# A change to a kernel

A Trainium2 kernel in raw Bass. Each change is traced through the code before it is run; then its result is given, and at the end why.

## The inputs

From the reference program:

~~~python
kernel_name = 'mk_adj_ffn_d1_adj_r2_e4a65a'
~~~

The reference program's inputs, by name, type and shape:

~~~text
x: float32 [4096, 128]
adj: float32 [4096, 4096]
L0_gnn_x2: float32 [4096, 128]
L0_gnn_eps1: float32 [1]
L0_gnn_eps2: float32 [1]
L0_gnn_W1: float32 [3, 128, 128]
L0_gnn_b1: float32 [3, 128]
L0_gnn_W2: float32 [3, 128, 128]
L0_gnn_b2: float32 [3, 128]
L0_gnn_Wm: float32 [128, 256]
L0_gnn_bm: float32 [128]
L0_ffn_Wg: float32 [8, 128]
L0_ffn_bg: float32 [8]
L0_ffn_W1: float32 [8, 512, 128]
L0_ffn_b1: float32 [8, 512]
L0_ffn_W2: float32 [8, 128, 512]
L0_ffn_b2: float32 [8, 128]
~~~

## The kernel

This version passes the check below. Parts that the changes do not touch are left out, as marked.

~~~python
from contextlib import ExitStack
import concourse.bass as bass
from concourse import mybir
P = 128
N = 4096
D = 128
NB = 512
BLOCKS = N // NB
KT = N // P
JT = NB // P
E = 8
TOP = 2
HID = 512
HC = HID // P
LAYERS = 3
EPS = 1e-5
KC = 2
NC = KT // KC
# ... lines 19 to 21 left out
TS = 256
TA = TS // P
GROUP_BLOCKS = (6, 2)
CAP = tuple(n * NB for n in GROUP_BLOCKS)
STRIDE = tuple(c + TS for c in CAP)
TILES = tuple((TOP * c // TS + E - 1 + 1) // 2 * 2 for c in CAP)
# ... lines 28 to 34 stand in the diff
U32 = mybir.dt.uint32
I32 = mybir.dt.int32
ALU = mybir.AluOpType
ACT = mybir.ActivationFunctionType
AX = mybir.AxisListType
C_EPS, C_CONV_B, C_BM, C_BG = 0, 2, 8, 9
C_ALL = 10
CHAIN = {0: ["h0"], 2: ["layer1"], 5: ["layer2"], 8: ["layer3"], 11: ["merge"], 13: ["rows"], 14: ["norm_a"],
         15: ["norm_b"], 17: ["normT"], 19: ["gates"], 21: ["top_a"], 22: ["top_b"], 24: ["rank"], 26: ["close"]}
LAST_CHAIN = {0: ["h0"], 1: ["layer1"], 2: ["layer2"], 3: ["layer3"], 4: ["merge"], 5: ["rows"], 6: ["norm_a", "norm_b"],
# ... lines 45 to 51 stand in the diff
    turns = []
    for t in range(KT):
        split = [t + AHEAD] if t + AHEAD < KT or b < BLOCKS - 1 else []
        stages = [x for x in CHAIN.get(t, []) if b > 0 and (x != "close" or b == GROUP_BLOCKS[0])]
# ... lines 56 to 62 stand in the diff
        def sem(name):
            return ctx.enter_context(nc.semaphore(name))
        Wsh = sb("Wsh", [P, 2 * HID], F32R)
        Wsl = sb("Wsl", [P, 2 * HID], F32R)
        raw = sb("raw", [P, RAW, KC * NB])
# ... lines 68 to 70 left out
        lh = sb("lh", [P, 2, NB], F32R)
        ll = sb("ll", [P, 2, NB], F32R)
        lnr = sb("lnr", [P, NB])
        KEEP = NB + 2 * TOP * JT
        keep = sb("keep", [P, KEEP])
# ... lines 76 to 82 stand in the diff
        th = sb("th", [P, 2, NB])
        tHh = sb("tHh", [P, 2, 2, NB], F32R)
        tHl = sb("tHl", [P, 2, 2, NB], F32R)
# ... lines 86 to 92 stand in the diff
        wgh = sb("wgh", [P, E], F32R)
        wgl = sb("wgl", [P, E], F32R)
        zero = sb("zero", [P, P])
        ident = sb("ident", [P, P])
        ones = sb("ones", [P, P])
# ... lines 98 to 106 left out
        topf = sb("topf", [P, JT, TOP])
        prob = sb("prob", [P, 3, JT])
        chose = sb("chose", [P, TOP, JT * E])
# ... lines 110 to 113 left out
        picked = sb("picked", [P, TOP, JT * E])
        slots = sb("slots", [P, TOP * JT], U32)
        MT = CAP[0] // TS
# ... lines 117 to 127 left out
        beyond = sb("beyond", [P, 2, GROUP_BLOCKS[0] * TOP * JT * E])
        rowf = sb("rowf", [P, GROUP_BLOCKS[0], TOP * JT])
        resrow = sb("resrow", [P, BLOCKS, TOP * JT], U32)
        with nc.sbuf_tensor("Xh", [P, KT, 2 * D], F32R) as Xh, nc.sbuf_tensor("Xl", [P, KT, 2 * D], F32R) as Xl:
            pass
        gathered = sb("gathered", [P, BLOCKS, TOP * JT, D])
        kept = sb("kept", [P, BLOCKS, KEEP])
        acc = [ctx.enter_context(nc.psum_tensor(f"acc{i}", [P, NB], F32)) for i in range(2)]
        lay = [ctx.enter_context(nc.psum_tensor(f"lay{i}", [P, NB], F32)) for i in range(2)]
        upP = [ctx.enter_context(nc.psum_tensor(f"up{i}", [P, NB], F32)) for i in range(2)]
        tin = ctx.enter_context(nc.psum_tensor("tin", [P, NB], F32))
        ty = ctx.enter_context(nc.psum_tensor("ty", [P, NB], F32))
        def f(ap):
            return ap.bitcast(F32)
        def rows(ap):
            return ap.rearrange("p (j d) -> p j d", j=JT)
        def by_expert(ap):
            return ap.rearrange("p (j e) -> p j e", e=E)
        keep_p = keep[:, NB:NB + TOP * JT].rearrange("p (i j) -> p i j", i=TOP)
        keep_slot = keep[:, NB + TOP * JT:KEEP]
        sums = [upP, acc]
# ... lines 149 to 157 stand in the diff
        adj_hi, adj_lo, gnn_done, acc_done = sem("adj_hi"), sem("adj_lo"), sem("gnn_done"), sem("acc_done")
        h_hi, h_split, lay_done = sem("h_hi"), sem("h_split"), sem("lay_done")
        merge_psum, merge_sb, merge_rows = sem("merge_psum"), sem("merge_sb"), sem("merge_rows")
        xn_done, ln_step, sd_done = sem("xn_done"), sem("ln_step"), sem("sd_done")
        ln_rstd, ln_done = sem("ln_rstd"), sem("ln_done")
        lnT_psum, xT_hi, xT_lo = sem("lnT_psum"), sem("xT_hi"), sem("xT_lo")
        gates_psum, gates_sb, gates_rows = sem("gates_psum"), sem("gates_sb"), sem("gates_rows")
        top_step, diff_done, exp_done = sem("top_step"), sem("diff_done"), sem("exp_done")
        chosen_done, ranks, rank_step, slots_done = sem("chosen_done"), sem("ranks"), sem("rank_step"), sem("slots_done")
        scatters, scattered, table_step, tables = sem("scatters"), sem("scattered"), sem("table_step"), sem("tables")
        rows_in = [sem(f"rows_in{i}") for i in range(WR)]
        weights_in = [sem(f"weights_in{i}") for i in range(WR)]
# ... lines 170 to 175 stand in the diff
        sum_step, summed = sem("sum_step"), sem("summed")
        locate_step, located = sem("locate_step"), sem("located")
        out_dma = sem("out_dma")
        LN_STEPS, TOP_STEPS, RANK_STEPS = 8, 5, 3
        def wait(eng, s, value):
            if not isinstance(value, int) or value > 0:
                eng.wait_ge(s, value)
        def at_block(t, j):
            return t[j] if isinstance(j, int) else t[bass.ds(j, 1)].rearrange("o p n -> (o p) n")
        def bodies(eng, body):
            body(0, 0, plan(0))
            body(1, 1, plan(1))
            with eng.Fori(1, GROUP_BLOCKS[0] // 2) as k:
                for par in range(2):
                    body(2 * k + par, par, plan(2))
            for b in range(GROUP_BLOCKS[0], BLOCKS + 1):
                body(b, b % 2, plan(b))
        def tile_turn(i, returned, turned, main, former):
            def has(k):
                return not isinstance(i, int) or 0 <= i + k < ALL_TILES
            if has(-2):
                returned(i - 2)
            if has(1):
                turned(i + 1)
            if has(0):
# ... lines 201 to 206 stand in the diff
            lo, hi = FIRST_TILE[1], ALL_TILES
            for i in range(lo, lo + 2):
                turn(i, i % WR)
            with eng.Fori(0, (hi - lo) // WR - 1) as k:
                for u in range(WR):
                    turn(WR * k + (lo + 2 + u), (lo + 2 + u) % WR)
            for i in range(hi - 2, hi + 2):
                turn(i, i % WR)
        block = ctx.enter_context(nc.Block())
        @block.sync
        def _(sp):
            def load_x(q):
                if q >= 2:
                    sp.wait_ge(x_lo, q - 1)
                    sp.wait_ge(x2_lo, q - 1)
                sp.dma_start(th[:, q % 2, :], x[q]).then_inc(x_in[q % 2], 16)
                sp.dma_start(rawx2[:, q % 2, :], x2[q]).then_inc(x2_in[q % 2], 16)
            def load_adj(b, c):
                wait(sp, adj_lo, KT * b + KC * (c - RAW) + KC)
                sp.dma_start(raw[:, c % RAW, :], adj[b, c] if isinstance(b, int) else
                             adj[bass.ds(b, 1), c].rearrange("o p n -> (o p) n")).then_inc(raw_in[c % RAW], 16)
            def tile_rows(base):
                return base.rearrange("(p a) d -> p (a d)", a=TA)
            def load_rows(i, slot, g):
                at = sp.value_load(tab[g][0:1, 0, i_of(i, g)], min_val=0, max_val=E * STRIDE[g] - TS)
                wait(sp, t_turned, i - WR + 1)
                sp.dma_start(xr[:, slot, :], tile_rows(xs[g][bass.ds(at, TS), :])).then_inc(rows_in[slot], 16)
# ... lines 234 to 240 stand in the diff
                    else bass.ds(i - FIRST_TILE[g], 1)
            def store_rows(i, slot, g):
                sp.wait_ge(t_out, i + 1)
                k = i - FIRST_TILE[g]
                dst = ys[g][k * TS:k * TS + TS, :] if isinstance(i, int) else ys[g][bass.ds(k * TS, TS), :]
                sp.dma_start(tile_rows(dst), tyr[:, slot % 2, :]).then_inc(t_stored[slot % 2], 16)
            def group_ready(g):
                sp.wait_ge(tables, g + 1)
                sp.wait_ge(scattered, 16 * TOP * JT * (GROUP_BLOCKS[0] if g == 0 else BLOCKS))
                sp.wait_ge(zero_out, 16 * E * (g + 1))
            def tiles(i, slot):
                if not isinstance(i, int) or i + 2 < ALL_TILES:
                    if isinstance(i, int) and i + 2 == FIRST_TILE[1]:
                        group_ready(1)
                    load_rows(i + 2, (slot + 2) % WR, group(i + 2))
                    load_weights(i + 2, (slot + 2) % WR, group(i + 2))
                if not isinstance(i, int) or i >= 2:
                    store_rows(i - 2, (slot - 2) % WR, group(i - 2))
            load_x(0)
            for c in range(2):
                load_adj(0, c)
# ... lines 262 to 267 stand in the diff
                    load_x(2 + (c - 2) // 2)
            for c in range(RAW):
                load_adj(1, c)
            def body(b, par, turns):
                if isinstance(b, int) and b == 0:
                    return
                for t, (g, _, stages, tile) in enumerate(turns):
                    if g is not None and g % KC == 0 and g // KC + RAW < NC:
                        load_adj(b, g // KC + RAW)
                    elif g is not None and g % KC == 0 and (not isinstance(b, int) or b < BLOCKS - 1):
                        load_adj(b + 1, g // KC + RAW - NC)
                    if t == 2:
                        wait(sp, xn_done, b - 1)
# ... lines 281 to 287 stand in the diff
                    if tile is not None:
                        tiles(tile, tile % WR)
                    if g == 28 or (g is None and "close" in stages):
                        sp.wait_ge(slots_done, b)
                        sp.dma_start(at_block(keepd, b - 1), keep[:, :]).then_inc(keep_out, 16)
            bodies(sp, body)
            last_tiles(sp, tiles)
            for j in range(BLOCKS):
                sp.wait_ge(summed, j + 1)
                sp.dma_start(out[j], kept[:, j, 0:NB]).then_inc(out_dma, 16)
            sp.wait_ge(out_dma, 16 * BLOCKS)
        @block.gpsimd
        def _(pool):
# ... lines 301 to 321 left out
            counting(steps_of[:, :, :], [[0, E], [TS, MT]])
            counting(tilei[:, :], [[1, TILES[0]]])
            def x2_low(q):
                pool.wait_ge(x_hi, 2 * q + 1)
                nc.gpsimd.tensor_tensor(Xl[:, JT * q:JT * q + JT, D:2 * D], rows(rawx2[:, q % 2, :]),
                                        f(Xh[:, JT * q:JT * q + JT, D:2 * D]), ALU.subtract).then_inc(x2_lo, 1)
            def x_low(q):
# ... lines 329 to 359 stand in the diff
                    at = pool.value_load(ends_at[g][0:1, e:e + 1], min_val=0, max_val=E * STRIDE[g] - TS)
# ... lines 361 to 371 stand in the diff
                pool.wait_ge(located, g + 1)
                first = g * GROUP_BLOCKS[0]
                for j in range(first, first + GROUP_BLOCKS[g]):
                    for i in range(TOP * JT):
                        pool.indirect_dma_start(
# ... lines 377 to 409 stand in the diff
        def _(pe):
            def three(ps, wh, wl, ih, il, start, stop):
                pe.matmul(ps, wh, ih, start=start, stop=False)
                pe.matmul(ps, wh, il, start=False, stop=False)
                return pe.matmul(ps, wl, ih, start=False, stop=stop)
            def gnn(b, par, s):
                if isinstance(b, int) and b == 0 and s % 4 == 0:
                    pe.wait_ge(x_lo, s // 4 + 1)
                    pe.wait_ge(x2_lo, s // 4 + 1)
                pe.wait_ge(adj_lo, KT * b + s + 1)
                for half in range(2):
                    if s == 0 and not (isinstance(b, int) and b < 2):
                        pe.wait_ge(h_split, 8 * (b - 2) + half + 1)
                    at = slice(half * D, half * D + D)
                    last = three(sums[par][half][:, :], Xh[:, s, at], Xl[:, s, at], Ah[:, s % RING, :],
                                 Al[:, s % RING, :], s == 0, s == KT - 1)
                    if s == KT - 1 and half == 0:
                        last.then_inc(acc_done, 1)
                last.then_inc(gnn_done, 1)
            def turn_rows(dst, src):
                for t in range(JT):
                    at = slice(t * P, t * P + P)
                    last = pe.transpose(dst[:, at], src[:, at], ident[:, :])
                return last
            def stage(name, j):
                if name.startswith("layer"):
                    l = int(name[5:])
                    for half in range(2):
                        pe.wait_ge(h_split, 8 * j + 2 * (l - 1) + half + 1)
                        at = slice((half * LAYERS + l - 1) * D, (half * LAYERS + l) * D)
                        three(lay[half][:, :], Wsh[:, at], Wsl[:, at], lh[:, half, :], ll[:, half, :], True, True)\
                            .then_inc(lay_done, 1)
                elif name == "merge":
                    for half in range(2):
                        pe.wait_ge(h_split, 8 * j + 6 + half + 1)
                        at = slice((2 * LAYERS + half) * D, (2 * LAYERS + half + 1) * D)
                        last = three(lay[0][:, :], Wsh[:, at], Wsl[:, at], lh[:, half, :], ll[:, half, :],
# ... lines 447 to 451 left out
                elif name == "normT":
                    pe.wait_ge(ln_done, BLOCKS + j + 1)
                    turn_rows(lay[0], lnr).then_inc(lnT_psum, 1)
                elif name == "gates":
                    pe.wait_ge(xT_lo, j + 1)
                    three(lay[1][0:E, :], wgh[:, :], wgl[:, :], xTh[:, :], xTl[:, :], True, True)\
# ... lines 458 to 464 left out
                elif name == "rank":
                    pe.wait_ge(chosen_done, j + 1)
                    pe.matmul(lay[1][:, 0:(JT + 1) * E], earlier[:, :], chosen[:, :], start=True, stop=False)
                    for t in range(JT):
                        m = JT - t
                        src = chosen[:, t * E:t * E + E].rearrange("p (o e) -> p o e", o=1).to_broadcast([P, m, E])
                        last = pe.matmul(lay[1][:, (t + 1) * E:(JT + 1) * E].rearrange("p (o e) -> p o e", e=E),
                                         ones[:, :], src, start=False, stop=(t == JT - 1))
                    last.then_inc(ranks, 1)
            def turn_tile(i, slot):
                pe.wait_ge(rows_in[slot], 16 * of_ring(i, slot))
                wait(pe, t_xlo, i)
                for a in range(TA):
# ... lines 478 to 503 stand in the diff
                pe.wait_ge(t_y, i + 1)
                for a in range(TA):
                    last = pe.transpose(ty[:, TS + a * P:TS + a * P + P], tyT[:, slot % 2, a * P:a * P + P], ident[:, :])
                last.then_inc(t_rows, 1)
            def tiles(i, slot):
                tile_turn(i, lambda k: return_tile(k, (slot - 2) % WR), lambda k: turn_tile(k, (slot + 1) % WR),
                          lambda k: up_tile(k, slot), lambda k: down_tile(k, (slot - 1) % WR))
            def body(b, par, turns):
                if isinstance(b, int) and b == 1:
                    pe.wait_ge(w_lo, 1)
                    pe.wait_ge(small_split, 3)
                for g, _, stages, tile in turns:
                    for name in stages:
# ... lines 517 to 520 left out
                    if g is not None:
                        gnn(b, par, g)
                    if tile is not None:
                        tiles(tile, tile % WR)
# ... lines 525 to 528 left out
        def _(act):
            def high(dst, src):
                return nc.scalar.activation(dst, src, ACT.Copy)
            def adj_high(b, k):
                c, slot = k // KC, (k // KC) % RAW
                act.wait_ge(raw_in[slot], 16 * (NC // RAW * b + c // RAW + 1))
                wait(act, gnn_done, KT * b + k - RING + 1)
                high(Ah[:, k % RING, :], raw[:, slot, (k % KC) * NB:(k % KC + 1) * NB]).then_inc(adj_hi, 1)
            def x_high(q, part):
                at = slice(JT * q, JT * q + JT)
                if part == 0:
                    act.wait_ge(x2_in[q % 2], 16 * (q // 2 + 1))
                    high(Xh[:, at, D:2 * D], rows(rawx2[:, q % 2, :])).then_inc(x_hi, 1)
                    act.wait_ge(ln_step, LN_STEPS * q + 4)
                    act.activation(nrm[:, 1, :], nrm[:, 0, :], ACT.Sqrt).then_inc(sd_done, 1)
# ... lines 544 to 558 stand in the diff
                    for half in range(2):
                        if half == 0:
                            act.wait_ge(acc_done, j + 1)
                        else:
                            act.wait_ge(gnn_done, KT * j + KT)
                        nc.scalar.activation(lh[:, half, :], sums[par][half][:, :], ACT.Copy,
                                             scale=eps1p[:, half:half + 1]).then_inc(h_hi, 1)
                elif name.startswith("layer"):
                    l = int(name[5:])
                    for half in range(2):
                        act.wait_ge(lay_done, 6 * j + 2 * (l - 1) + half + 1)
                        bias = smallS[:, C_CONV_B + half * LAYERS + l - 1:C_CONV_B + half * LAYERS + l]
                        nc.scalar.activation(hbuf[:, half, :], lay[half][:, :], ACT.Relu, bias=bias)
                        nc.scalar.activation(lh[:, half, :], lay[half][:, :], ACT.Relu, bias=bias)\
                            .then_inc(h_hi, 1)
                elif name == "merge":
                    act.wait_ge(merge_psum, j + 1)
                    nc.scalar.activation(hbuf[:, 0, :], lay[0][:, :], ACT.Identity,
                                         bias=smallS[:, C_BM:C_BM + 1]).then_inc(merge_sb, 1)
                elif name == "norm_b":
                    act.wait_ge(ln_step, LN_STEPS * (BLOCKS + j) + 4)
                    act.activation(nrm[:, 1, :], nrm[:, 0, :], ACT.Sqrt).then_inc(sd_done, 1)
                elif name == "normT":
                    act.wait_ge(lnT_psum, j + 1)
                    wait(act, gates_psum, j)
                    high(xTh[:, :], lay[0][:, :]).then_inc(xT_hi, 1)
                elif name == "gates":
                    act.wait_ge(gates_psum, j + 1)
                    nc.scalar.activation(hbuf[0:E, 1, :], lay[1][0:E, :], ACT.Identity,
                                         bias=smallS[0:E, C_BG:C_BG + 1]).then_inc(gates_sb, 1)
                elif name == "top_b":
                    act.wait_ge(diff_done, j + 1)
                    nc.scalar.activation(prob[:, 1, :], prob[:, 0, :], ACT.Exp).then_inc(exp_done, 1)
            def turned_tile(i, slot):
# ... lines 593 to 598 stand in the diff
                    act.wait_ge(t_up, 2 * i + pair + 1)
# ... lines 600 to 612 stand in the diff
            def body(b, par, turns):
                first = isinstance(b, int) and b == 0
                for g, split, stages, tile in turns:
                    for name in stages:
                        stage(name, b - 1, 1 - par)
                    if tile == 0:
                        turned_tile(0, 0)
                    for k in split:
                        adj_high(b, k)
# ... lines 622 to 629 stand in the diff
                adj_high(0, k)
            for part in range(2):
                x_high(0, part)
            adj_high(0, AHEAD - 1)
            act.wait_ge(small_in, 32)
            high(wgh[:, :], wgS[:, :]).then_inc(small_split, 1)
# ... lines 636 to 638 left out
        def _(dve):
            def low(dst, src, hi):
                return nc.vector.tensor_tensor(dst, src, f(hi), ALU.subtract)
            def adj_low(b, k):
                dve.wait_ge(adj_hi, KT * b + k + 1)
                low(Al[:, k % RING, :], raw[:, (k // KC) % RAW, (k % KC) * NB:(k % KC + 1) * NB],
                    Ah[:, k % RING, :]).then_inc(adj_lo, 1)
            def variance(use, src):
                base = LN_STEPS * use
                for t in range(JT):
                    last = nc.vector.bn_stats(stats[:, t, :], src[:, t * D:t * D + D])
# ... lines 650 to 652 left out
                nc.vector.tensor_tensor(mom[:, 1, :], stats[:, :, 1], stats[:, :, 4], ALU.subtract)
# ... lines 654 to 657 left out
                nc.vector.tensor_scalar(mom[:, 4, :], mom[:, 2, :], 1.0 / D, EPS, ALU.mult, ALU.add)\
# ... lines 659 to 662 left out
            def normalise(use, dst, src):
# ... lines 664 to 675 left out
                for t in range(JT):
                    at = slice(t * D, t * D + D)
                    last = nc.vector.tensor_scalar(dst[:, at], src[:, at], mean[:, t:t + 1], nrm[:, 5, t:t + 1],
                                                   ALU.subtract, ALU.mult)
                last.then_inc(ln_done, 1)
            def x_prepare(q, part):
                at = slice(JT * q, JT * q + JT)
                if part == 0:
                    dve.wait_ge(x_in[q % 2], 16 * (q // 2 + 1))
                    variance(q, th[:, q % 2, :])
                elif part == 1:
                    normalise(q, th[:, q % 2, :], th[:, q % 2, :])
                else:
                    dve.wait_ge(x_hi, 2 * q + 2)
                    low(Xl[:, at, 0:D], rows(th[:, q % 2, :]), Xh[:, at, 0:D]).then_inc(x_lo, 1)
            def stage(name, j, par):
                if name == "h0":
                    for half in range(2):
                        dve.wait_ge(h_hi, 8 * j + half + 1)
                        nc.vector.scalar_tensor_tensor(out=ll[:, half, :], in0=sums[par][half][:, :],
                                                       scalar=eps1p[:, half:half + 1], in1=f(lh[:, half, :]),
                                                       op0=ALU.mult, op1=ALU.subtract).then_inc(h_split, 1)
# ... lines 698 to 702 left out
                elif name == "rows":
                    dve.wait_ge(merge_rows, j + 1)
                    dve.wait_ge(xres_in, 16 * j + 16)
                    wait(dve, keep_out, 16 * j)
                    nc.vector.tensor_tensor(keep[:, 0:NB], lay[1][:, :], xres[:, :], ALU.add).then_inc(xn_done, 1)
                elif name == "norm_a":
                    dve.wait_ge(xn_done, j + 1)
                    variance(BLOCKS + j, keep)
                elif name == "norm_b":
                    wait(dve, scattered, 16 * TOP * JT * j)
                    normalise(BLOCKS + j, lnr, keep)
# ... lines 714 to 716 left out
                elif name == "top_a":
# ... lines 718 to 725 left out
                    nc.vector.tensor_tensor(prob[:, 0, :], top[:, :, 1], top[:, :, 0], ALU.subtract)\
# ... lines 727 to 732 left out
                elif name == "top_b":
# ... lines 734 to 738 left out
                    for i in range(TOP):
# ... lines 740 to 746 left out
                elif name == "rank":
# ... lines 748 to 754 left out
                    for i in range(TOP):
# ... lines 756 to 762 left out
                    nc.vector.tensor_copy(slots[:, :], keep_slot).then_inc(slots_done, 1)
                elif name == "close":
                    close(0 if j < GROUP_BLOCKS[0] else 1)
            table_steps = [0]
            def close(g):
# ... lines 768 to 779 left out
                then(nc.vector.tensor_tensor(tokens, nextslot[:, :], bases[g][:, :], ALU.subtract))
# ... lines 781 to 787 left out
                nc.vector.tensor_tensor(tokens, ends, tiles_of, ALU.subtract)
                then(nc.vector.tensor_tensor(ge, tilei[:, 0:n].rearrange("p (i o) -> p i o", o=1)
                                             .to_broadcast([1, n, E]), wide(ends[0:1], [1, n, E]), ALU.is_ge))
                nc.vector.scalar_tensor_tensor(out=shifts, in0=tokens, scalar=float(TS), in1=bases[g][:, :],
                                               op0=ALU.mult, op1=ALU.subtract)
                then(nc.vector.tensor_tensor(ge_tiles, ge, wide(tiles_of[0:1], [1, n, E]), ALU.mult))
                nc.vector.tensor_copy(moved[g][:, 0:1], shifts[:, 0:1])
                nc.vector.tensor_tensor(moved[g][:, 1:E], shifts[:, 1:E], shifts[:, 0:E - 1], ALU.subtract)
# ... lines 796 to 799 left out
                then(nc.vector.tensor_tensor(each(3), tilei[:, 0:n], each(1), ALU.subtract))
                then(nc.vector.tensor_scalar(each(5), each(3), float(TS), None, ALU.mult))
                then(nc.vector.tensor_tensor(each(6), each(4), each(5), ALU.add))
                nc.vector.tensor_tensor(tab[g][:, 0, :], each(6), each(2), ALU.mult)
                nc.vector.tensor_tensor(tab[g][:, 1, :], each(0), each(2), ALU.mult).then_inc(tables, 1)
# ... lines 805 to 810 stand in the diff
                    dve.wait_ge(t_relu, 2 * i + pair + 1)
# ... lines 812 to 817 stand in the diff
                dve.wait_ge(t_rows, i + 1)
                nc.vector.tensor_copy(tyr[:, par, :], ty[:, TS:2 * TS]).then_inc(t_out, 1)
            def tiles(i, slot):
                tile_turn(i, lambda k: return_tile(k, (slot - 2) % WR), lambda k: turned_tile(k, (slot + 1) % WR),
                          lambda k: split_tile(k, slot), lambda k: None)
            def locate(g):
                dve.wait_ge(kept_in[g], 16 * GROUP_BLOCKS[g])
                first, n = g * GROUP_BLOCKS[0], GROUP_BLOCKS[g]
                def of_block(i, j):
                    return by_expert(beyond[:, i, j * TOP * JT * E:(j + 1) * TOP * JT * E])
                def wide(ap):
                    return ap.rearrange("p (o e) -> p o e", o=1).to_broadcast([P, TOP * JT, E])
                def slot(j):
                    return kept[:, first + j, NB + TOP * JT:KEEP]
                for j in range(n):
                    last = nc.vector.tensor_tensor(of_block(0, j), slot(j).rearrange("p (i o) -> p i o", o=1)
                                                   .to_broadcast([P, TOP * JT, E]), wide(bases[g][:, :]), ALU.is_ge)
# ... lines 835 to 844 left out
                for j in range(n):
                    last = nc.vector.tensor_tensor(resrow[:, first + j, :], rowf[:, j, :], slot(j), ALU.add)
                last.then_inc(located, 1)
            def sum_up(j):
                dve.wait_ge(gather_in[j], 16 * TOP * JT)
                for i in range(TOP):
                    for t in range(JT):
                        at = slice(t * D, t * D + D)
                        last = nc.vector.scalar_tensor_tensor(
                            out=kept[:, j, at], in0=gathered[:, j, i * JT + t, :],
                            scalar=kept[:, j, NB + i * JT + t:NB + i * JT + t + 1], in1=kept[:, j, at],
# ... lines 856 to 858 left out
                        dve.wait_ge(sum_step, j + 1)
                last.then_inc(summed, 1)
            def body(b, par, turns):
                for g, split, stages, tile in turns:
                    for name in stages:
# ... lines 864 to 870 stand in the diff
                    if isinstance(b, int) and b == 0 and g % 4 < 2 and g // 4 + 1 < BLOCKS:
                        x_prepare(g // 4 + 1, g % 4)
                    if tile is not None:
                        tiles(tile, tile % WR)
            for k in range(AHEAD - 1):
                adj_low(0, k)
            for part in range(3):
                x_prepare(0, part)
# ... lines 879 to 889 left out
            for j in range(BLOCKS):
                sum_up(j)
def kernel(x, adj, L0_gnn_x2, L0_gnn_eps1, L0_gnn_eps2, L0_gnn_W1, L0_gnn_b1, L0_gnn_W2, L0_gnn_b2, L0_gnn_Wm,
           L0_gnn_bm, L0_ffn_Wg, L0_ffn_bg, L0_ffn_W1, L0_ffn_b1, L0_ffn_W2, L0_ffn_b2):
    import numpy as np
    import concourse.bacc as bacc
    from concourse.bass_utils import run_bass_kernel_spmd
    def row_blocks(a):
        return np.ascontiguousarray(np.asarray(a).reshape(BLOCKS, JT, P, D).transpose(0, 2, 1, 3)).reshape(BLOCKS, P, NB)
    adj_l = np.asarray(adj).reshape(BLOCKS, NB, NC, KC, P).transpose(0, 2, 4, 3, 1)
    adj_l = np.ascontiguousarray(adj_l).reshape(BLOCKS, NC, P, KC * NB)
    wm = np.asarray(L0_gnn_Wm)
    wsm = np.concatenate([np.asarray(w)[i].T for w in (L0_gnn_W1, L0_gnn_W2) for i in range(LAYERS)]
                         + [wm[:, 0:D].T, wm[:, D:2 * D].T], axis=1)
    w1 = np.asarray(L0_ffn_W1).transpose(0, 2, 1)
    w2 = np.asarray(L0_ffn_W2).reshape(E, D, HC, P).transpose(0, 3, 2, 1).reshape(E, P, HC * D)
    bset = np.zeros((E, P, BS), np.float32)
    bset[:, :, 0:HC] = np.asarray(L0_ffn_b1).reshape(E, HC, P).transpose(0, 2, 1)
    bset[:, :, HC] = np.asarray(L0_ffn_b2)
    small = np.zeros((P, C_ALL), np.float32)
    small[:, C_EPS] = np.asarray(L0_gnn_eps1)[0]
    small[:, C_EPS + 1] = np.asarray(L0_gnn_eps2)[0]
    small[:, C_CONV_B:C_CONV_B + LAYERS] = np.asarray(L0_gnn_b1).T
    small[:, C_CONV_B + LAYERS:C_CONV_B + 2 * LAYERS] = np.asarray(L0_gnn_b2).T
    small[:, C_BM] = np.asarray(L0_gnn_bm)
# ... lines 915 to 931 stand in the diff
~~~

## The check

Each version is built for the chip and then run in the instruction-level simulator with its race detector on. The run must end, and the outputs must be finite and agree with the reference within bounds. A version can fail by a data race, a semaphore race, a deadlock, NaN or inf, wrong values, a read of memory that it has not written, or a refusal by the build. The simulator fills memory that was never written with NaN and refuses most reads of bytes that still belong to an earlier tile.

## Change 1, to the kernel above

~~~diff
--- before.py
+++ after.py
@@ -28,7 +28,7 @@
 FIRST_TILE = (0, TILES[0])
 ALL_TILES = sum(TILES)
 WR = 4
-WS = 4 * HID
+WS = 2 * HID
 BS = 8
 F32 = mybir.dt.float32
 F32R = mybir.dt.float32r
@@ -45,7 +45,8 @@
               7: ["normT"], 8: ["gates"], 9: ["top_a"], 10: ["top_b"], 11: ["rank"], 12: ["close"]}
 IN_BODY_7 = 12
 FIRST_STEP = 7
-SPLIT_W = {0: {12: 0, 20: 1, 28: 2}, 1: {4 * i: 3 + i for i in range(E - 2)}}
+SPLIT_W = 12
+POOL_TILES = IN_BODY_7 + 12
 def plan(b):
     if b == BLOCKS:
         return [(None, [], LAST_CHAIN.get(t, []), IN_BODY_7 + t) for t in range(TILES[0] - IN_BODY_7)]
@@ -56,7 +57,7 @@
         before, after = ((t + u - FIRST_STEP) * IN_BODY_7 // (KT - FIRST_STEP) for u in range(2))
         turns.append((t, split, stages, before if b == BLOCKS - 1 and before >= 0 and after > before else None))
     return turns
-def gnn_mixture(nc, adj, x, x2, wsm, wraw, wg, small, bset, out, wset, keepd, xs, ys):
+def gnn_mixture(nc, adj, x, x2, wsm, wraw, wg, small, out, keepd, xs, ys):
     with ExitStack() as ctx:
         def sb(name, shape, dt=F32):
             return ctx.enter_context(nc.sbuf_tensor(name, shape, dt))
@@ -76,7 +77,8 @@
         xres = sb("xres", [P, NB])
         xTh = sb("xTh", [P, NB], F32R)
         xTl = sb("xTl", [P, NB], F32R)
-        wbuf = sb("wbuf", [P, WR, WS + BS], F32R)
+        wbuf = sb("wbuf", [P, WR, WS + BS])
+        wsplit = [sb(f"wsplit{m}", [P, 2, 2, HID], F32R) for m in range(2)]
         xr = sb("xr", [P, WR, TS])
         tTh = sb("tTh", [P, 2, TS], F32R)
         tTl = sb("tTl", [P, 2, TS], F32R)
@@ -86,7 +88,7 @@
         tyT = sb("tyT", [P, 2, TS])
         tyr = sb("tyr", [P, 2, TS])
         rawx2 = sb("rawx2", [P, 2, NB])
-        stage_w = sb("stage_w", [P, 2, 2 * HID])
+        stage_w = sb("stage_w", [P, 2 * HID])
         smallS = sb("smallS", [P, C_ALL])
         eps1p = sb("eps1p", [P, 2])
         wgS = sb("wgS", [P, E])
@@ -149,9 +151,8 @@
         small_in = sem("small_in")
         x_in = [sem(f"x_in{i}") for i in range(2)]
         x2_in = [sem(f"x2_in{i}") for i in range(2)]
-        w_in = [sem(f"w_in{i}") for i in range(2)]
         raw_in = [sem(f"raw_in{i}") for i in range(RAW)]
-        xres_in, wset_out, zero_out, keep_out = sem("xres_in"), sem("wset_out"), sem("zero_out"), sem("keep_out")
+        xres_in, w_in, zero_out, keep_out = sem("xres_in"), sem("w_in"), sem("zero_out"), sem("keep_out")
         ends_known = sem("ends_known")
         const_step, consts, small_split = sem("const_step"), sem("consts"), sem("small_split")
         x_hi, x_lo, x2_lo, w_hi, w_lo = sem("x_hi"), sem("x_lo"), sem("x2_lo"), sem("w_hi"), sem("w_lo")
@@ -170,6 +171,8 @@
         t_turned, t_xhi, t_xlo, t_up, t_relu = sem("t_turned"), sem("t_xhi"), sem("t_xlo"), sem("t_up"), sem("t_relu")
         t_hi, t_lo, t_down, t_y, t_rows = sem("t_hi"), sem("t_lo"), sem("t_down"), sem("t_y"), sem("t_rows")
         t_out = sem("t_out")
+        t_whi, t_wlo_pool, t_wlo_dve = ([sem(f"t_w{m}{part}") for m in ("up", "down")]
+                                        for part in ("hi", "lo_pool", "lo_dve"))
         t_stored = [sem(f"t_stored{i}") for i in range(2)]
         kept_in = [sem(f"kept_in{i}") for i in range(2)]
         gather_in = [sem(f"gather_in{i}") for i in range(BLOCKS)]
@@ -201,6 +204,20 @@
                 main(i)
             if has(-1):
                 former(i - 1)
+        def weights_low(eng, m, i, slot):
+            eng.wait_ge(t_whi[m], i + 1)
+            eng.tensor_tensor(wsplit[m][:, slot % 2, 1, :], wbuf[:, slot, m * HID:(m + 1) * HID],
+                              f(wsplit[m][:, slot % 2, 0, :]), ALU.subtract)\
+                .then_inc(t_wlo_pool[m] if by_pool(i) else t_wlo_dve[m], 1)
+        def wait_weights(eng, m, i):
+            if by_pool(i):
+                eng.wait_ge(t_wlo_pool[m], i + 1)
+            else:
+                eng.wait_ge(t_wlo_dve[m], i + 1 - POOL_TILES)
+        def of_ring(i, slot):
+            return i // WR + 1 if isinstance(i, int) else (i - slot) // WR + 1
+        def by_pool(i):
+            return isinstance(i, int) and i < POOL_TILES
         def group(i):
             return 0 if isinstance(i, int) and i < FIRST_TILE[1] else 1
         def last_tiles(eng, turn):
@@ -234,7 +251,7 @@
             def load_weights(i, slot, g):
                 e = sp.value_load(tab[g][0:1, 1, i_of(i, g)], min_val=0, max_val=E - 1)
                 wait(sp, t_y, i - WR + 1)
-                sp.dma_start(f(wbuf[:, slot, :]), wset[bass.ds(e, 1)].rearrange("o p n -> (o p) n"))\
+                sp.dma_start(wbuf[:, slot, :], wraw[bass.ds(e, 1)].rearrange("o p n -> (o p) n"))\
                     .then_inc(weights_in[slot], 16)
             def i_of(i, g):
                 return slice(i - FIRST_TILE[g], i - FIRST_TILE[g] + 1) if isinstance(i, int) \
@@ -262,6 +279,7 @@
             sp.dma_start(smallS[:, :], small).then_inc(small_in, 16)
             sp.dma_start(wgS[:, :], wg).then_inc(small_in, 16)
             load_x(1)
+            sp.dma_start(stage_w[:, :], wsm).then_inc(w_in, 16)
             for c in range(2, NC):
                 load_adj(0, c)
                 if c % 2 == 0 and 2 + (c - 2) // 2 < BLOCKS:
@@ -281,7 +299,6 @@
                         sp.dma_start(xres[:, :], at_block(x, b - 1)).then_inc(xres_in, 16)
                     if isinstance(b, int) and b == BLOCKS - 1 and t == FIRST_STEP - 3:
                         group_ready(0)
-                        sp.wait_ge(wset_out, 16 * (E + 1))
                         for i in range(2):
                             load_rows(i, i, 0)
                             load_weights(i, i, 0)
@@ -329,31 +346,15 @@
                 pool.wait_ge(x_hi, 2 * q + 2)
                 nc.gpsimd.tensor_tensor(Xl[:, JT * q:JT * q + JT, 0:D], rows(th[:, q % 2, :]),
                                         f(Xh[:, JT * q:JT * q + JT, 0:D]), ALU.subtract).then_inc(x_lo, 1)
-            def w_low(i):
-                pool.wait_ge(w_hi, i + 1)
-                if i == 0:
-                    hi, lo = Wsh[:, :], Wsl[:, :]
-                    nc.gpsimd.tensor_tensor(lo, stage_w[:, 0, :], f(hi), ALU.subtract).then_inc(w_lo, 1)
-                    return
-                w = wbuf[:, (i - 1) % WR, 0:WS].rearrange("p (m h n) -> p m h n", m=2, h=2)
-                src = stage_w[:, i % 2, :].rearrange("p (m n) -> p m n", m=2)
-                nc.gpsimd.tensor_tensor(w[:, :, 1, :], src, f(w[:, :, 0, :]), ALU.subtract).then_inc(w_lo, 1)
-            def load_w(i):
-                if i >= 2:
-                    pool.wait_ge(w_lo, i - 1)
-                pool.dma_start(stage_w[:, i % 2, :], wsm if i == 0 else wraw[i - 1]).then_inc(w_in[i % 2], 16)
-            def store_w(e):
-                pool.wait_ge(w_lo, e + 2)
-                pool.dma_start(wset[e, :, 0:WS], f(wbuf[:, e % WR, 0:WS])).then_inc(wset_out, 16)
-            def scatter(j, g):
-                pool.wait_ge(slots_done, j + 1)
-                pool.sem_inc(scatters, 1)
-                for i in range(TOP):
-                    for t in range(JT):
-                        pool.indirect_dma_start(
-                            out=xs[g][:, :], in_=lnr[:, t * D:t * D + D], in_offset=None,
-                            out_offset=bass.IndirectOffsetOnAxis(ap=slots[:, i * JT + t:i * JT + t + 1], axis=0)
-                        ).then_inc(scattered, 16)
+            def scatter(j, g, pieces=range(TOP * JT)):
+                if 0 in pieces:
+                    pool.wait_ge(slots_done, j + 1)
+                    pool.sem_inc(scatters, 1)
+                for p in pieces:
+                    at = p % JT * D
+                    pool.indirect_dma_start(
+                        out=xs[g][:, :], in_=lnr[:, at:at + D], in_offset=None,
+                        out_offset=bass.IndirectOffsetOnAxis(ap=slots[:, p:p + 1], axis=0)).then_inc(scattered, 16)
             def fill_behind(g):
                 pool.wait_ge(ends_known, g + 1)
                 for e in range(E):
@@ -361,11 +362,9 @@
                     pool.dma_start(xs[g][bass.ds(at, TS), :].rearrange("(p a) d -> p a d", a=TA),
                                  zero[:, :].rearrange("p (o d) -> p o d", o=1).to_broadcast([P, TA, D]))\
                         .then_inc(zero_out, 16)
-            def load_kept(g):
-                first = g * GROUP_BLOCKS[0]
-                pool.wait_ge(keep_out, 16 * (first + GROUP_BLOCKS[g]))
-                for j in range(first, first + GROUP_BLOCKS[g]):
-                    pool.dma_start(kept[:, j, :], keepd[j]).then_inc(kept_in[g], 16)
+            def load_kept(j):
+                pool.wait_ge(keep_out, 16 * (j + 1))
+                pool.dma_start(kept[:, j, :], keepd[j]).then_inc(kept_in[0 if j < GROUP_BLOCKS[0] else 1], 16)
             def gather(g):
                 for k in range(2):
                     pool.wait_ge(t_stored[k], 16 * (FIRST_TILE[g] + TILES[g]) // 2)
@@ -377,33 +376,45 @@
                             out=gathered[:, j, i, :], out_offset=None, in_=ys[g][:, :],
                             in_offset=bass.IndirectOffsetOnAxis(ap=resrow[:, j, i:i + 1], axis=0)
                         ).then_inc(gather_in[j], 16)
+            def weights(i):
+                if by_pool(i + 1):
+                    weights_low(pool, 0, i + 1, (i + 1) % WR)
+                if by_pool(i):
+                    weights_low(pool, 1, i, i % WR)
             x2_low(0)
-            for i in range(2):
-                load_w(i)
-            pool.dma_start(wset[:, :, WS:WS + BS], bset).then_inc(wset_out, 16)
-            for b in range(2):
-                for s in range(KT):
-                    if b == 0 and s % 4 == 0 and s // 4 + 1 < BLOCKS:
-                        x2_low(s // 4 + 1)
-                        x_low(s // 4 + 1)
-                    if s in SPLIT_W[b]:
-                        i = SPLIT_W[b][s]
-                        w_low(i)
-                        if i > 0:
-                            store_w(i - 1)
-                        if i + 2 < E + 1:
-                            load_w(i + 2)
+            for q in range(1, BLOCKS):
+                x2_low(q)
+                x_low(q)
+                if q == SPLIT_W // 4 + 1:
+                    pool.wait_ge(w_hi, 1)
+                    nc.gpsimd.tensor_tensor(Wsl[:, :], stage_w[:, :], f(Wsh[:, :]), ALU.subtract).then_inc(w_lo, 1)
             scatter(0, 0)
             with pool.Fori(1, GROUP_BLOCKS[0] - 1) as j:
                 scatter(j, 0)
             scatter(GROUP_BLOCKS[0] - 1, 0)
             fill_behind(0)
-            scatter(BLOCKS - 2, 1)
-            pool.wait_ge(gnn_done, KT * BLOCKS)
-            load_kept(0)
-            scatter(BLOCKS - 1, 1)
+            for b in range(BLOCKS - 1, BLOCKS + 1):
+                pieces = []
+                for t, (_, _, stages, tile) in enumerate(plan(b)):
+                    if tile == 0:
+                        weights_low(pool, 0, 0, 0)
+                    if tile is not None:
+                        weights(tile)
+                    if b == BLOCKS and t == 0:
+                        pool.wait_ge(gnn_done, KT * BLOCKS)
+                    if b == BLOCKS and t < GROUP_BLOCKS[0]:
+                        load_kept(t)
+                    if "rank" in stages:
+                        pieces = list(range(TOP * JT))
+                    n = 1 if b < BLOCKS else TOP * JT
+                    if pieces:
+                        scatter(b - 1, 1, pieces[0:n])
+                    pieces = pieces[n:]
             fill_behind(1)
-            load_kept(1)
+            for j in range(GROUP_BLOCKS[0], BLOCKS):
+                load_kept(j)
+            for g in range(2):
+                gather(g)
             for g in range(2):
                 gather(g)
         @block.tensor
@@ -478,26 +489,26 @@
                     at = slice(a * P, a * P + P)
                     last = pe.transpose(tin[:, at], xr[:, slot, at], ident[:, :])
                 last.then_inc(t_turned, 1)
-            def of_ring(i, slot):
-                return i // WR + 1 if isinstance(i, int) else (i - slot) // WR + 1
             def up_tile(i, slot):
-                pe.wait_ge(weights_in[slot], 16 * of_ring(i, slot))
+                wait_weights(pe, 0, i)
                 pe.wait_ge(t_xlo, i + 1)
                 for pair in range(2):
                     wait(pe, t_relu, 2 * i - 1 + pair)
                     for half in range(2):
                         c = 2 * pair + half
                         last = three(upP[pair][:, half * TS:half * TS + TS],
-                                     wbuf[:, slot, c * P:c * P + P], wbuf[:, slot, HID + c * P:HID + c * P + P],
+                                     wsplit[0][:, slot % 2, 0, c * P:c * P + P],
+                                     wsplit[0][:, slot % 2, 1, c * P:c * P + P],
                                      tTh[:, slot % 2, :], tTl[:, slot % 2, :], True, True)
                     last.then_inc(t_up, 1)
             def down_tile(i, slot):
+                wait_weights(pe, 1, i)
                 pe.wait_ge(t_lo, 2 * i + 2)
                 wait(pe, t_out, i)
                 for c in range(HC):
                     hid = (slice(None), slot % 2, c // 2, slice((c % 2) * TS, (c % 2) * TS + TS))
-                    last = three(ty[:, 0:TS], wbuf[:, slot, 2 * HID + c * P:2 * HID + c * P + P],
-                                 wbuf[:, slot, 3 * HID + c * P:3 * HID + c * P + P], tHh[hid], tHl[hid],
+                    last = three(ty[:, 0:TS], wsplit[1][:, slot % 2, 0, c * P:c * P + P],
+                                 wsplit[1][:, slot % 2, 1, c * P:c * P + P], tHh[hid], tHl[hid],
                                  c == 0, c == HC - 1)
                 last.then_inc(t_down, 1)
             def return_tile(i, slot):
@@ -544,15 +555,13 @@
                 elif part == 1:
                     act.wait_ge(ln_done, q + 1)
                     high(Xh[:, at, 0:D], rows(th[:, q % 2, :])).then_inc(x_hi, 1)
-            def w_high(i):
-                act.wait_ge(w_in[i % 2], 16 * (i // 2 + 1))
-                if i == 0:
-                    high(Wsh[:, :], stage_w[:, 0, :]).then_inc(w_hi, 1)
-                    return
-                if i > WR:
-                    act.wait_ge(wset_out, 16 * (i - WR + 1))
-                w = wbuf[:, (i - 1) % WR, 0:WS].rearrange("p (m h n) -> p m h n", m=2, h=2)
-                high(w[:, :, 0, :], stage_w[:, i % 2, :].rearrange("p (m n) -> p m n", m=2)).then_inc(w_hi, 1)
+            def weights_high(m, i, slot):
+                act.wait_ge(weights_in[slot], 16 * of_ring(i, slot))
+                if m == 0:
+                    wait(act, t_up, 2 * (i - 1))
+                else:
+                    wait(act, t_down, i - 1)
+                high(wsplit[m][:, slot % 2, 0, :], wbuf[:, slot, m * HID:(m + 1) * HID]).then_inc(t_whi[m], 1)
             def stage(name, j, par):
                 if name == "h0":
                     wait(act, merge_psum, j)
@@ -593,6 +602,7 @@
                 act.wait_ge(t_turned, i + 1)
                 wait(act, t_up, 2 * (i - 1))
                 high(tTh[:, slot % 2, :], tin[:, 0:TS]).then_inc(t_xhi, 1)
+                weights_high(0, i, slot)
             def relu_tile(i, slot):
                 for pair in range(2):
                     wait(act, t_lo, 2 * (i - 1) + pair + 1)
@@ -600,13 +610,14 @@
                     for half in range(2):
                         c, at = 2 * pair + half, slice(half * TS, half * TS + TS)
                         last = nc.scalar.activation(th[:, pair, at], upP[pair][:, at], ACT.Relu,
-                                                    bias=f(wbuf[:, slot, WS + c:WS + c + 1]))
+                                                    bias=wbuf[:, slot, WS + c:WS + c + 1])
                     last.then_inc(t_relu, 1)
+                weights_high(1, i, slot)
             def sum_tile(i, slot):
                 wait(act, t_rows, i - 1)
                 act.wait_ge(t_down, i + 1)
                 nc.scalar.activation(tyT[:, slot % 2, :], ty[:, 0:TS], ACT.Identity,
-                                     bias=f(wbuf[:, slot, WS + HC:WS + HC + 1])).then_inc(t_y, 1)
+                                     bias=wbuf[:, slot, WS + HC:WS + HC + 1]).then_inc(t_y, 1)
             def tiles(i, slot):
                 tile_turn(i, lambda k: None, lambda k: turned_tile(k, (slot + 1) % WR),
                           lambda k: relu_tile(k, slot), lambda k: sum_tile(k, (slot - 1) % WR))
@@ -622,8 +633,9 @@
                     if first:
                         if g % 2 == 0 and g // 4 + 1 < BLOCKS:
                             x_high(g // 4 + 1, g % 4 // 2)
-                    if isinstance(b, int) and g in SPLIT_W.get(b, {}):
-                        w_high(SPLIT_W[b][g])
+                        if g == SPLIT_W:
+                            act.wait_ge(w_in, 16)
+                            high(Wsh[:, :], stage_w[:, :]).then_inc(w_hi, 1)
                     if tile is not None:
                         tiles(tile, tile % WR)
             for k in range(AHEAD - 1):
@@ -805,6 +817,8 @@
             def turned_tile(i, slot):
                 dve.wait_ge(t_xhi, i + 1)
                 low(tTl[:, slot % 2, :], tin[:, 0:TS], tTh[:, slot % 2, :]).then_inc(t_xlo, 1)
+                if not by_pool(i):
+                    weights_low(dve, 0, i, slot)
             def split_tile(i, slot):
                 for pair in range(2):
                     wait(dve, t_down, i - 1)
@@ -812,6 +826,8 @@
                     nc.vector.tensor_copy(tHh[:, slot % 2, pair, :], th[:, pair, :]).then_inc(t_hi, 1)
                     dve.wait_ge(t_hi, 2 * i + pair + 1)
                     low(tHl[:, slot % 2, pair, :], th[:, pair, :], tHh[:, slot % 2, pair, :]).then_inc(t_lo, 1)
+                if not by_pool(i):
+                    weights_low(dve, 1, i, slot)
             def return_tile(i, slot):
                 par = slot % 2
                 wait(dve, t_stored[par], 8 * (i - par))
@@ -864,7 +880,7 @@
                         stage(name, b - 1, 1 - par)
                     if tile == 0:
                         turned_tile(0, 0)
-                    if g is None and "merge" in stages:
+                    if g is None and "gates" in stages:
                         locate(0)
                     for k in split:
                         adj_low(b, k)
@@ -915,17 +931,16 @@
     small[0:E, C_BG] = np.asarray(L0_ffn_bg)
     arrays = {
         "adj_l": adj_l, "x_rows": row_blocks(x), "x2_rows": row_blocks(L0_gnn_x2),
-        "wsm": np.ascontiguousarray(wsm), "wraw": np.ascontiguousarray(np.concatenate([w1, w2], axis=2)),
-        "wg": np.ascontiguousarray(np.asarray(L0_ffn_Wg).T), "small": small, "bset": bset,
+        "wsm": np.ascontiguousarray(wsm), "wraw": np.ascontiguousarray(np.concatenate([w1, w2, bset], axis=2)),
+        "wg": np.ascontiguousarray(np.asarray(L0_ffn_Wg).T), "small": small,
     }
     nc = bacc.Bacc("TRN2", target_bir_lowering=False, num_devices=1, dynamic_dma_scratch_size=4096)
     args = [nc.dram_tensor(n, a.shape, F32, kind="ExternalInput").ap() for n, a in arrays.items()]
     out = nc.dram_tensor("out_rows", (BLOCKS, P, NB), F32, kind="ExternalOutput").ap()
-    wset = nc.dram_tensor("wset", (E, P, WS + BS), F32, kind="Internal").ap()
     keepd = nc.dram_tensor("keepd", (BLOCKS, P, NB + 2 * TOP * JT), F32, kind="Internal").ap()
     xs = [nc.dram_tensor(f"slots{g}", (E * STRIDE[g], D), F32, kind="Internal").ap() for g in range(2)]
     ys = [nc.dram_tensor(f"results{g}", (TS * TILES[g], D), F32, kind="Internal").ap() for g in range(2)]
-    gnn_mixture(nc, *args, out, wset, keepd, xs, ys)
+    gnn_mixture(nc, *args, out, keepd, xs, ys)
     r = run_bass_kernel_spmd(nc, [arrays], core_ids=[0])
     got = np.asarray(r.results[0]["out_rows"])
     return got.reshape(BLOCKS, P, JT, D).transpose(0, 2, 1, 3).reshape(N, D)
~~~

### Trace

1. Hunks in order.
 - `WS` 4*HID→2*HID; `SPLIT_W` = 12; `POOL_TILES` = 24. `bset` and `wset` leave the signature.
 - `wbuf` becomes F32 and narrower. New `wsplit[0..1]`; `stage_w` halves.
 - Semaphores: a single `w_in`; `wset_out` goes; `t_whi`, `t_wlo_pool`, `t_wlo_dve` are added, two each.
 - Helpers `weights_low`, `wait_weights`, `of_ring`, `by_pool`.
 - Sync: loads weights from `wraw`, loads `wsm` into `stage_w`, drops the `wset_out` wait.
 - Pool: `w_low`, `load_w`, `store_w` removed; `scatter` in pieces; `load_kept(j)` per block; a new schedule over plan(7) and plan(8); gather loops at the end.
 - Tensor: matmuls read `wsplit`. ACT: `weights_high`. Vector: `weights_low` from tile 24; `locate(0)` moves to "gates".
 - Host: `bset` is concatenated into `wraw`.

2. Space and shapes. `wbuf` goes from 4*2056*4 = 32896 bytes to 4*1032*4 = 16512. `wsplit` adds 2*2*2*512*4 = 16384. `stage_w` goes from 8192 to 4096. The total shrinks. `wraw` rows are 512+512+8 = 1032 wide, equal to `WS + BS`. Six semaphores are added; of the 256 on the core some are reserved.

3. `wsm`. `sp.dma_start(stage_w[:, :], wsm).then_inc(w_in, 16)` is followed on ACT at b=0, g=12 by `act.wait_ge(w_in, 16)` and the write of `Wsh` with `w_hi`. Pool, at q = 12//4+1 = 4, waits `w_hi` 1. Could Pool block ACT? Before that, `x_low(4)` needs `x_hi` 10, which ACT gives at g=14, after g=12. No cycle. Tensor waits `w_lo` 1 at b=1, so `Wsl` is written before use.

4. `wsplit` reuse. `weights_high(0, i)` waits `t_up` 2*(i-1): at i=2 that is 2, both pairs of tile 0, the earlier user of slot 0. `weights_high(1, i)` waits `t_down` i-1: at i=2 that is 1, tile 0 done. The low-part reader and writer of tile i-2 precede those matmuls through `wait_weights`. The low write waits `t_whi[m]` i+1, so it is ordered too. Closed.

5. `wbuf` reuse. `load_weights(i)` waits `t_y` i-3, the end of tile i-4. The bias read by `sum_tile` ends at `t_y`; `relu_tile` and both splits precede the tile's `t_down`. Its first read, `weights_high(0, i, slot)`, waits `weights_in[slot]` at 16*of_ring. For tile 34 in the loop (slot 2), (34-2)//4+1 = 9; tiles 2, 6, ..., 34 are nine loads. The bias reads come later on ACT. Closed.

6. Handover at tile 24. CAP is (3072, 1024) and TILES is (32, 16), so 48 tiles in all. Pool's `weights(23)` does the down half of 23 and skips up 24. Vector's `turned_tile(24)`, in turn 23, finds `by_pool` false and does it. The wait for 24 is 25-24 = 1 on `t_wlo_dve`. Loop tiles 34..45 are not ints, so both sides choose Vector. Counts agree.

7. Deadlock in a turn? In turn i, Tensor does return i-2, turn i+1, up i, down i-1. Up i needs the split made in turn i-1 (tile 0 specially, by `weights_low(pool, 0, 0, 0)`). Down i-1 needs the split after `relu_tile(i-1)`, also in turn i-1. ACT's `weights_high(0, i+1)` needs `t_up` 2*i, from turn i-1. Every dependency points to an earlier turn or an earlier part of this one.

8. Pool's scatter schedule. In b=7 "rank" is at t=24, and eight pieces go out at t=24..31, one each. Tile 11 falls at t=31 because 24*12//25 = 11. Vector's norm_b for j=7 at b=8, t=6 waits `scattered` 896. Pool needs only turns through 11 for that, which precede on all engines. In b=8, "rank" at t=11 comes with tile 23, and all eight pieces go out. `group_ready(1)` comes at tile 30, t=18, after Vector's "close" at t=12, and of what it waits for Pool then has only `fill_behind(1)` ahead. No cycle.

9. `kept` and `gathered` follow the released `Xh`/`Xl` names. `pool.wait_ge(gnn_done, KT * BLOCKS)` at b=8, t=0 precedes the first `load_kept`. `load_kept` runs at t=0..5, with `keep_out` at most 96 needed. `locate(0)` at t=8 waits `kept_in[0]` 96, six loads of 16. Closed.

10. End of Pool. The hunk removes `load_kept(1)`, adds a loop over `load_kept(j)`, and adds `for g in range(2):` / `gather(g)`. The unchanged context lines just below it are again `for g in range(2):` / `gather(g)`. Does the program now gather twice? The old text had one such loop, as context; the new text has both at the same level. The calls run as gather(0), gather(1), gather(0), gather(1).

11. What orders the second round? `gather` waits `t_stored` at 256 and then 384, and `located` at 1 and 2. All hold already after the first round. Each indirect DMA writes `gathered[:, j, i, :]` and increments `gather_in[j]`. Nothing in the visible code makes Pool wait on `gather_in` or `summed`; the complete change to this tail shows only the repeated loops.

12. The reader. `sum_up(j)` does `dve.wait_ge(gather_in[j], 16 * TOP * JT)`, that is 128, the total of the first round's eight DMAs. It then reads `in0=gathered[:, j, i * JT + t, :]`. The second round rewrites `gathered[:, 0, 0, :]` with no order against that read. The bytes written are equal, so the numbers stay right, but the race stands.

13. Data race or semaphore race? `gather_in[j]` now ends at 256 while Vector waits at 128, so increments of the second round are also unordered with that wait. By timing, first-round gather(0) is issued when tiles 0..31 are stored, long before gather(1) passes 384. Wait 0 is therefore likely already satisfied by round one when the second round begins. The second round's first DMA touches `gathered[:, 0, 0, :]` before it posts its increment, so the unordered write is met first.

14. Weighing. The weight split, handover, aliasing and scatter schedule close. The duplicated gather loop is certain on every schedule: it rewrites `gathered` against unordered reads by Vector. A semaphore race on `gather_in` is the second reading of the same fault. The forecast is a data race.

Verdict before the run: it fails with a data race (chance of passing: 5 in 100).

### Result

The version failed with a data race.

~~~text
RaceCondition: Single-core race (core 0)
WRITE(gathered) without proper synchronization with prior op READ(gathered) which is DVE instruction #1256, but this WRITE is only synchronized with DVE instructions through #1255. The current op is SDMA packets on SWDGE queue 0 (qPoolDynamic) engines 0,1,2,3,4,5,6,7,8,9,10,11,12,13,14,15 (#152 on engine 0).
Prior Instruction I-10481 : DVE TensorScalarPtr wait:S[gather_in0]>=128 out=[dt.float32@kept_set:[[4224, 128], [1, 128]]] in=[dt.float32@gathered_set:[[8192, 128], [1, 128]], dt.float32@kept_set+512:[[4224, 128], [1, 1]], dt.float32@kept_set:[[4224, 128], [1, 128]]] op0=AluOpType.mult reverse0=False op1=AluOpType.add reverse1=False apply_transpose=False is_tensor_scalar_addr=False is_scalar_tensor_tensor=True is_tensor_tensor_scan=False negate_second_output=False 
Current Instruction I-2645 :  PL DMACopy out=[dt.float32@gathered_set:[[8192, 128], [1, 128]]] in=[dt.float32@results0_set:[[128, 8192], [1, 128]], dt.uint32@resrow_set:[[64, 128], [1, 1]], R[Pool_last_index_2643]] queue=qPoolDynamic mode=Copy oob_is_err=True cce_op=AluOpType.bypass single_packet=False ant_dge_precooked=False  update:S[gather_in0]+=16
  F
~~~

## Trying a fix

Steps 10 to 12 found it. DVE #1256 is the `sum_up(0)` read after `gather_in0>=128`; the Pool DMA I-2645, from `results0` into `gathered`, is ordered only through DVE #1255. It fits the repeated `gather(0)`. The message is cut after `F`.

~~~diff
--- before.py
+++ after.py
@@ -414,6 +414,4 @@
             for j in range(GROUP_BLOCKS[0], BLOCKS):
                 load_kept(j)
-            for g in range(2):
-                gather(g)
             for g in range(2):
                 gather(g)
~~~

With one round, each `gather_in[j]` receives eight increments of 16 and ends at the awaited 128, and every `gathered` slice is written once before `sum_up` reads it. No space or other count changes. The new per-block `load_kept` and the weight split already ran in the failing version up to this race. The remaining risk is a fault later in the final summation or in the output values, which the early stop could have hidden. Chance of passing: 94 in 100.

The patched version passed the check.

The run confirms that one gather round passes the whole check; the patched version was not run on a chip. It does not prove the weight split, the scatter in pieces or the per-block `load_kept` apart from one another. The patch cures the fault: it deletes the repeated calls and adds no wait. It gives up no overlap and no part of the change, and no second place to mend shows in the printed lines.

## Why change 1 failed

The rule, that a write must be ordered after an earlier read of the same bytes, comes from the message. Before the change Pool had one gather loop, so no gather came after the counts that `sum_up` awaits, and no wait of Pool on Vector's sums was needed.

On a chip, harm is unclear (not run). `ys` has no writer after the stores that `gather` waits for, so the second round rewrites likely identical values.

The trace in hindsight. The verdict before the run was right. Steps 10 to 12 decided it, and they hold. The result settles step 13's choice in favour of the write. Step 13's "long before gather(1) passes 384" rests on a guess about timing; its final count of 256 is right, 16 DMAs of 16. Step 8's "tile 11 falls at t=31" recounts: 24*12//25 = 11, 25*12//25 = 12. Step 9's early `kept` loads and the weight split of steps 4 to 7 drew no complaint before this race, and the patched version, with those lines unchanged, passed. The bodies of `locate` and `close` are partly left out.

To carry over. When a change rewrites the tail of an engine's program, read the added lines together with the context just below them: a repeated DMA loop can rewrite its buffer after the reader's semaphore count has already been met.
